# A change to a kernel

A Trainium2 kernel in Tile for eight cores. Each change is traced through the code before it is run; then its result is given, and at the end why.

## The inputs

From the reference program:

~~~python
kernel_name = 'mk_seq_postln_d1_jaxref_r4_ce2c85'
~~~

The reference program's inputs, by name, type and shape, before any split over the cores:

~~~text
L0_attn_x: bfloat16 [1, 4096, 256]
L0_attn_W_in: bfloat16 [1024, 256]
L0_attn_W_conv: bfloat16 [512, 1, 4]
L0_attn_b_conv: bfloat16 [512]
L0_attn_W_dt: bfloat16 [512, 512]
L0_attn_b_dt: bfloat16 [512]
L0_attn_W_B: bfloat16 [16, 512]
L0_attn_W_C: bfloat16 [16, 512]
L0_attn_A_log: bfloat16 [512, 16]
L0_attn_W_out: bfloat16 [256, 512]
L0_ffn_router_weight: bfloat16 [32, 256]
L0_ffn_e_score_bias: bfloat16 [32]
L0_ffn_gate_up_proj: bfloat16 [32, 256, 256]
L0_ffn_down_proj: bfloat16 [32, 256, 128]
L0_ffn_shared_gate_w: bfloat16 [256, 256]
L0_ffn_shared_up_w: bfloat16 [256, 256]
L0_ffn_shared_down_w: bfloat16 [256, 256]
~~~

## The kernel

This version passes the check below.

~~~python
from contextlib import nullcontext
import numpy as np
from concourse import mybir
import concourse.bass as bass
F = mybir.dt.float32
B = mybir.dt.bfloat16
ALU = mybir.AluOpType
AF = mybir.ActivationFunctionType
GROUPS = [list(range(8))]
NJ = 4
ALL = ("core_a", "core_b", "hbm")
def input_shard_spec():
    return {"L0_ffn_gate_up_proj": (ALL, None, None), "L0_ffn_down_proj": (ALL, None, None)}
def _consts():
    k = np.arange(128)
    ident = np.eye(128, dtype=np.float32)
    ysel = np.zeros((128, 4, 32), np.float32)
    for g in range(4):
        ysel[:, g, :] = (8 * g + k[:, None] // 16) == np.arange(32)[None, :]
    mask = np.ones((8, NJ), np.float32)
    mask[0, 0] = 0.0
    return ident, ysel.reshape(128, -1), mask
def _weave(main, sides):
    live = [[g, at, rate, 0.0] for g, at, rate in sides]
    for i, _ in enumerate(main):
        for s in live:
            if i >= s[1] and s[0] is not None:
                s[3] += s[2]
                while s[3] >= 1.0 and s[0] is not None:
                    s[3] -= 1.0
                    if next(s[0], "end") == "end":
                        s[0] = None
    rest = [s[0] for s in live if s[0] is not None]
    while rest:
        rest = [g for g in rest if next(g, "end") != "end"]
class _InOrder:
    def __init__(self, tc, eng):
        self.tc, self.eng, self.on = tc, eng, False
    def __getattr__(self, name):
        fn = getattr(self.eng, name)
        def call(*a, **k):
            r = fn(*a, **k)
            if self.on:
                self.tc.keep_in_program_order(r)
            return r
        return call
def kernel(tc, ins, outs):
    nc = tc.nc
    V, G, S, P = (_InOrder(tc, e) for e in (nc.vector, nc.gpsimd, nc.scalar, nc.tensor))
    Y = nc.sync
    I = {k.replace("L0_", ""): v for k, v in ins.items()}
    x = I["attn_x"]
    out = outs[0]
    ident_c, ysel_c, mask_c = _consts()
    ident_d = nc.inline_tensor(ident_c, name="c_ident")
    ysel_d = nc.inline_tensor(ysel_c, name="c_ysel")
    mask_d = nc.inline_tensor(mask_c, name="c_mask")
    with (
        tc.sbuf_pool(name="w", bufs=1) as wp,
        tc.sbuf_pool(name="st", bufs=2) as st,
        tc.sbuf_pool(name="fr", bufs=1) as fr,
        tc.sbuf_pool(name="sc", bufs=3) as sc,
        tc.sbuf_pool(name="bk", bufs=1) as bk,
        tc.psum_pool(name="py", bufs=1) as py,
        tc.psum_pool(name="pm", bufs=5) as pm,
        tc.psum_pool(name="pa", bufs=2) as pa,
    ):
        wz = wp.tile([128, 128], B, name="wz")
        V.memset(wz[:], 0.0)
        wu = py.tile([128, 128], F, name="wu", tag="yp")
        for _ in range(40):
            P.matmul(wu[:], wz[:], wz[:], start=True, stop=True)
        identf = wp.tile([128, 128], F, name="identf")
        S.dma_start(out=identf[:], in_=ident_d[:])
        win_n = st.tile([128, 4, 256], B, name="win_n", tag="gn", bufs=2)
        wi = I["attn_W_in"][:, :].rearrange("(c p) h -> p c h", p=128)
        S.dma_start(out=win_n[:], in_=wi[:, 0:4])
        warm = wp.tile([128, 1], F, name="warm")
        S.activation(warm[:], wz[:, 0:1], AF.Tanh)
        pid = Y.partition_id()
        xn = wp.tile([128, NJ, 256], B, name="xn")
        x4 = x[0].rearrange("(j r p) h -> r p j h", j=NJ, r=8)
        xsrc = x4[bass.ds(pid, 1)].rearrange("a p j h -> (a p) j h")
        Y.dma_start(out=xn[:, 0:1], in_=xsrc[:, 0:1])
        xh = wp.tile([NJ, 3, 256], B, name="xh")
        xf = x[0]
        xm = xf.rearrange("(m i) h -> m i h", i=128)[:, 125:128, :]
        Y.dma_start(out=xh[1:NJ], in_=xm[bass.ds(pid + 7, 3, 8)])
        Y.dma_start(out=xh[0:1], in_=xf[bass.ds(((pid + 7) % 8) * 128 + 125, 3), :].unsqueeze(0))
        mk = wp.tile([NJ, 1], F, name="mk")
        Y.dma_start(out=mk[:], in_=mask_d[bass.ds(pid, 1), :].rearrange("a p -> p a"))
        Y.dma_start(out=xn[:, 1:NJ], in_=xsrc[:, 1:NJ])
        wconv = wp.tile([128, 4, 4], B, name="wconv")
        S.dma_start(out=wconv[:], in_=I["attn_W_conv"][:, 0, :].rearrange("(b p) k -> p b k", p=128))
        wdt_n = st.tile([128, 4, 512], B, name="wdt_n", tag="gn4", bufs=1)
        S.dma_start(out=wdt_n[:], in_=I["attn_W_dt"][:, :].rearrange("(c p) h -> p c h", p=128))
        brow = wp.tile([1, 2, 512], B, name="brow")
        Y.dma_start(out=brow[:, 0, :], in_=I["attn_b_conv"][:].unsqueeze(0))
        Y.dma_start(out=brow[:, 1, :], in_=I["attn_b_dt"][:].unsqueeze(0))
        wbc_n = st.tile([32, 512], B, name="wbc_n", bufs=1)
        Y.dma_start(out=wbc_n[0:16, :], in_=I["attn_W_B"][:, :])
        Y.dma_start(out=wbc_n[16:32, :], in_=I["attn_W_C"][:, :])
        alog = wp.tile([8, 128], B, name="alog")
        al = I["attn_A_log"][:, :].flatten().rearrange("(b s a q) -> s b a q", b=4, s=8, a=2)
        for a_ in range(2):
            Y.dma_start(out=alog[4 * a_:4 * a_ + 4, :], in_=al[bass.ds(pid, 1), :, a_, :].rearrange("s b q -> (s b) q"))
        winz_n = st.tile([128, 4, 256], B, name="winz_n", tag="gn", bufs=2)
        Y.dma_start(out=winz_n[:], in_=wi[:, 4:8])
        ident = wp.tile([128, 128], B, name="ident")
        V.tensor_copy(ident[:], identf[:])
        ev = [0]
        def evac(dst, src):
            ev[0] += 1
            if ev[0] % 2:
                V.tensor_copy(dst, src)
            else:
                S.copy(dst, src)
        def tbank():
            return pm.tile([128, 8, 128], B, name="tb", tag="mm")
        winT = wp.tile([128, 2, 2, 512], B, name="winT")
        def prep_win(half, src):
            t = tbank()
            for k in range(2):
                for c in range(4):
                    P.transpose(t[:, 4 * k + c, :], src[:, c, 128 * k:128 * k + 128], ident[:])
            t = t[:].rearrange("p (k c) m -> p k c m", k=2)
            o = winT[:, half].rearrange("p k (c m) -> p k c m", c=4)
            S.copy(o[:, :, 0:2], t[:, :, 0:2])
            (S.copy if half else V.tensor_copy)(o[:, :, 2:4], t[:, :, 2:4])
        xT = wp.tile([128, 2, NJ, 131], B, name="xT")
        def prep_x(j0, j1):
            t = tbank()
            for j in range(j0, j1):
                for k in range(2):
                    P.transpose(t[:, 4 * k + j, :], xn[:, j, 128 * k:128 * k + 128], ident[:])
            V.tensor_copy(xT[:, :, j0:j1, 3:131], t[:].rearrange("p (k j) m -> p k j m", k=2)[:, :, j0:j1])
        prep_x(0, 1)
        prep_win(0, win_n)
        def widen(parts):
            t = pm.tile([128, 4, 128], F, name="tw", tag="mm")
            for slot, part in enumerate(parts):
                n = part.shape[0]
                P.matmul(t[:, slot, :], part, ident[0:n, :], start=True, stop=True)
            return t
        V.tensor_scalar(xh[:], xh[:], mk[:], None, ALU.mult)
        for k in range(2):
            t = widen([xh[:, i, 128 * k:128 * k + 128] for i in range(3)])
            evac(xT[:, k, :, 0:3], t[:, 0:3, 0:NJ].rearrange("p i j -> p j i"))
        wcf = wp.tile([128, 4, 4], F, name="wcf")
        V.tensor_copy(wcf[:], wconv[:])
        dg = wp.tile([128, 4, 4, 128], B, name="dg")
        for b in range(4):
            for k in range(4):
                (V if k < 2 else G).tensor_scalar(dg[:, b, k, :], ident[:], wcf[:, b, k:k + 1], None, ALU.mult)
        wdtT = wp.tile([128, 4, 512], B, name="wdtT")
        wbcT = wp.tile([128, 4, 2, 8, 16], B, name="wbcT")
        def prep_front():
            for cc in range(2):
                t = tbank()
                for c2 in range(2):
                    for o in range(4):
                        ci = 2 * cc + c2
                        P.transpose(t[:, 4 * c2 + o, :], wdt_n[:, o, 128 * ci:128 * ci + 128], ident[:])
                evac(wdtT[:, 2 * cc:2 * cc + 2, :].rearrange("p c (o m) -> p (c o) m", o=4), t[:])
            t = widen([wbc_n[:, 128 * c:128 * c + 128] for c in range(4)])
            for i in range(2):
                (V.tensor_copy if i else S.copy)(wbcT[:, :, i], t[:, 0:4, 16 * i:16 * i + 16].unsqueeze(2).to_broadcast([128, 4, 8, 16]))
        V.tensor_scalar(brow[:, 1, :], brow[:, 1, :], 2.0, None, ALU.mult)
        ones1 = wp.tile([1, 128], B, name="ones1")
        V.memset(ones1[:], 1.0)
        mhalf = wp.tile([128, 1], F, name="mhalf")
        V.memset(mhalf[:], -0.5)
        aneg = wp.tile([128, 8], F, name="aneg")
        def prep_late():
            t = widen([alog[:]])
            S.activation(aneg[:], t[:, 0, 0:8], AF.Exp)
            V.tensor_scalar(aneg[:], aneg[:], -1.0, None, ALU.mult)
        last = {"exp": None, "silu": None}
        def after(ins):
            return tc.issue_after(ins) if ins is not None else nullcontext()
        recvs, bcs = [], []
        recv2 = fr.tile([128, 2, 8, 128], F, name="recv2")
        def front(j):
            xi2 = fr.tile([128, 2, 4, 131], B, name="xi2", tag="xi2")
            xi_hi, xi_lo = xi2[:, 0], xi2[:, 1]
            for b2 in range(2):
                ps = pm.tile([128, 2, 256], F, name="xi_ps", tag="mm")
                for b in range(2):
                    bb = 2 * b2 + b
                    for k in range(2):
                        P.matmul(ps[:, b, 0:131], winT[:, 0, k, 128 * bb:128 * bb + 128], xT[:, k, j, :],
                                 start=(k == 0), stop=(k == 1))
                S.copy(xi_hi[:, 2 * b2:2 * b2 + 2, :], ps[:, :, 0:131])
                V.tensor_tensor(xi_lo[:, 2 * b2:2 * b2 + 2, :], ps[:, :, 0:131], xi_hi[:, 2 * b2:2 * b2 + 2, :], ALU.subtract)
            yield
            if j == 0:
                prep_x(1, NJ)
                prep_front()
            ca = pm.tile([128, 4, 128], F, name="ca", tag="mm")
            for b in range(4):
                P.matmul(ca[:, b, :], brow[:, 0, 128 * b:128 * b + 128], ones1[:], start=True, stop=False)
                for q, xi in enumerate((xi_hi, xi_lo)):
                    for k in range(4):
                        P.matmul(ca[:, b, :], dg[:, b, k, :], xi[:, b, k:k + 128], start=False, stop=(q == 1 and k == 3))
            if j == 0:
                for _ in range(30):
                    P.matmul(wu[:], wz[:], wz[:], start=True, stop=True)
            th = fr.tile([128, 4, 128], F, name="th", tag="xi2")
            with after(last["exp"] if j == 1 else None):
                S.activation(th[:], ca[:], AF.Tanh, scale=0.5)
            yield
            u2 = fr.tile([128, 4, 128], F, name="u2")
            V.scalar_tensor_tensor(u2[:], th[:], 1.0, ca[:], ALU.add, ALU.mult)
            uh = fr.tile([128, 4, 128], B, name="uh")
            ul = fr.tile([128, 4, 128], B, name="ul")
            V.tensor_copy(uh[:], u2[:])
            (G if j else V).tensor_tensor(ul[:], u2[:], uh[:], ALU.subtract)
            yield
            dtp = pm.tile([128, 4, 128], F, name="dtp", tag="mm")
            for b in range(4):
                P.matmul(dtp[:, b, :], brow[:, 1, 128 * b:128 * b + 128], ones1[:], start=True, stop=False)
                for q, uu in enumerate((uh, ul)):
                    for c in range(4):
                        P.matmul(dtp[:, b, :], wdtT[:, c, 128 * b:128 * b + 128], uu[:, c, :], start=False, stop=(q == 1 and c == 3))
            pay = fr.tile([128, 2, 4, 128], F, name="pay")
            S.activation(pay[:, 0], dtp[:], AF.Softplus, scale=0.5)
            bcp = pm.tile([128, 2, 128], F, name="bcp", tag="mm")
            for i in range(2):
                for q, uu in enumerate((uh, ul)):
                    for c in range(4):
                        P.matmul(bcp[:, i, :], wbcT[:, c, i].rearrange("p d n -> p (d n)"), uu[:, c, :], start=(q == 0 and c == 0), stop=(q == 1 and c == 3))
            bcm = fr.tile([128, 2, 128], F, name="bcm")
            S.copy(bcm[:], bcp[:])
            yield
            V.scalar_tensor_tensor(pay[:, 1], u2[:], 0.125, pay[:, 0], ALU.mult, ALU.mult)
            if j == 0:
                prep_late()
            made[j] = (pay, bcm)
            yield
        made = {}
        def send(j):
            pay, bcm = made.pop(j)
            recv = recv2[64 * (j % 2):64 * (j % 2) + 64]
            bce = fr.tile([128, 8, 256], F, name="bce", bufs=2)
            with tc.collective(replica_groups=GROUPS, shared_outs=[recv, bce[:]], sems=3, stream="f") as cc:
                s0, s1, s2 = cc.sems
                n0 = cc.remote_dma_broadcast_einops(recv[:, 0], pay[:, 0], remote_sem=s0, rearrange="R (S p) b f -> S (b p) R f")
                n2 = cc.remote_dma_broadcast_einops(recv[:, 1], pay[:, 1], remote_sem=s2, rearrange="R (S p) b f -> S (b p) R f")
                n1 = cc.remote_dma_broadcast_einops(bce[:], bcm[:].rearrange("p i f -> p (i f)"), remote_sem=s1, repeat="R p f -> S p R f")
                cc.wait_inc(s0, n0, acquire=[recv[:, 0]])
                cc.wait_inc(s2, n2, acquire=[recv[:, 1]])
                cc.wait_inc(s1, n1, acquire=[bce[:]])
            recvs.append(recv)
            bcs.append(bce)
            yield
        hl = [wp.tile([128, 8], F, name=f"hl{i}") for i in range(2)]
        yrs = []
        UNITS = [(j, (0, 1)) for j in range(NJ)]
        PIECES = [(u, g, hf) for u, (j, hfs) in enumerate(UNITS) for g in (0, 4, 1, 5, 2, 6, 3, 7) for hf in hfs]
        def load(i):
            u, g, hf = PIECES[i]
            j = UNITS[u][0]
            rr = slice(4 * hf, 4 * hf + 4)
            dw = sc.tile([128, 2, 512], F, name="dw", bufs=8)
            for k in range(2):
                src = recvs[j][8 * g:8 * g + 8, k, rr, :].rearrange("p r f -> p (r f)")
                Y.dma_start(out=dw[:, k, :], in_=src.unsqueeze(1).to_broadcast([8, 16, 512]))
            ac = 4 * (g % 2) + g // 2
            if True:
                last["exp"] = S.activation(dw[:, 0, :], dw[:, 0, :], AF.Exp, scale=aneg[:, ac:ac + 1]).ins
            return dw
        def on_pool(i):
            return i >= 16 and i % 4 == 3
        def mul(i, dw):
            u, g, hf = PIECES[i]
            d1 = dw[:, 1, :].rearrange("p (r f) -> p r f", r=4)
            bc = bcs[UNITS[u][0]][:].rearrange("p r (k f) -> p r k f", k=2)
            (G if on_pool(i) else V).tensor_tensor(d1, d1, bc[:, 4 * hf:4 * hf + 4, 0, :], ALU.mult)
        ysel = wp.tile([128, 4, 32], F, name="ysel")
        Y.dma_start(out=ysel[:], in_=ysel_d[:, :].rearrange("p (a m) -> p a m", m=32))
        def scan():
            n = len(PIECES)
            ahead = [load(i) for i in range(5)]
            for i in range(4):
                if i < 2 or on_pool(i):
                    mul(i, ahead[i])
            hcs, due = [], []
            for i, (u, g, hf) in enumerate(PIECES):
                j, hfs = UNITS[u]
                nt = 64 * len(hfs)
                rr = slice(4 * hf, 4 * hf + 4)
                if i + 5 < n:
                    ahead.append(load(i + 5))
                if i + 4 < n and on_pool(i + 4):
                    mul(i + 4, ahead[i + 4])
                if i + 2 < n and not on_pool(i + 2):
                    mul(i + 2, ahead[i + 2])
                dw = ahead[i]
                if g == 0 and hf == hfs[0]:
                    yp = py.tile([128, 512], F, name="yp", tag="yp")
                    ysb = sc.tile([64, 8, nt], F, name="ysb", tag="ysb", bufs=1)
                if hf == hfs[0]:
                    init = hl[(u + 1) % 2][:, g:g + 1] if u else 0.0
                h = sc.tile([128, 512], F, name="h", bufs=3)
                V.tensor_tensor_scan(h[:], dw[:, 0, :], dw[:, 1, :], init, ALU.mult, ALU.add)
                init = h[:, 511:512]
                bc = bcs[j][:].rearrange("p r (k f) -> p r k f", k=2)
                hC = sc.tile([128, 512], F, name="hC", bufs=5)
                G.tensor_tensor(hC[:].rearrange("p (r f) -> p r f", r=4), h[:].rearrange("p (r f) -> p r f", r=4), bc[:, rr, 1, :], ALU.mult)
                if hf == hfs[-1] and u < len(UNITS) - 1:
                    G.tensor_copy(hl[u % 2][:, g:g + 1], h[:, 511:512])
                hcs.append((g, hf, hC))
                if len(hcs) == 4:
                    for g_, hf_, hC_ in hcs:
                        r0 = 64 * hf_ + 32 * (g_ // 4)
                        P.matmul(yp[r0:r0 + 32, :], ysel[:, g_ % 4, :], hC_[:], start=(g_ % 4 == 0), stop=(g_ % 4 == 3))
                    hcs = []
                if due and i == due[0][0]:
                    due.pop(0)[1]()
                if g == 7 and hf == hfs[-1]:
                    ends = unit_end(u, yp, ysb)
                    due += [(i + 1, ends[0]), (i + 2, ends[1])]
                yield
            for _, fn in due:
                fn()
        def unit_end(u, yp, ysb):
            def copy():
                S.copy(ysb[:, 0:4, :], yp[0:64, :].rearrange("p (r f) -> p r f", r=4))
                S.copy(ysb[:, 4:8, :], yp[64:128, :].rearrange("p (r f) -> p r f", r=4))
            def send():
                yr = bk.tile([128, 4, 128], F, name="yr", tag="yr", bufs=1)
                with tc.collective(replica_groups=GROUPS, shared_outs=[yr[:]], sems=1, stream="y") as cc:
                    (s0,) = cc.sems
                    n0 = cc.remote_dma_broadcast_einops(yr[:], ysb[:], remote_sem=s0, rearrange="R (b p) S f -> S (R p) b f", sizes={"p": 16})
                    cc.wait_inc(s0, n0, acquire=[yr[:]])
                yrs.append(yr)
            return copy, send
        wall = [wp.tile([128, 8, 768], B, name=f"wall{e}") for e in range(4)]
        wsh = wp.tile([128, 2, 768], B, name="wsh")
        woutT = wp.tile([128, 4, 256], B, name="woutT")
        rT = wp.tile([128, 2, 128], B, name="rT")
        ebias = wp.tile([128, 32], F, name="ebias")
        def prep_moe():
            gn = st.tile([128, 4, 2, 256], B, name="gn", tag="gn4", bufs=1)
            Y.dma_start(out=gn[:], in_=I["ffn_gate_up_proj"][:, :, :].rearrange("e (c p) h -> p e c h", p=128))
            dn = st.tile([128, 4, 2, 128], B, name="dn", tag="gn", bufs=2)
            Y.dma_start(out=dn[:], in_=I["ffn_down_proj"][:, :, :].rearrange("e (c p) i -> p e c i", p=128))
            prep_win(1, winz_n)
            wout_n = st.tile([128, 2, 512], B, name="wout_n", tag="gn", bufs=2)
            Y.dma_start(out=wout_n[:], in_=I["attn_W_out"][:, :].rearrange("(c p) h -> p c h", p=128))
            rt_n = st.tile([32, 256], B, name="rt_n", bufs=1)
            Y.dma_start(out=rt_n[:], in_=I["ffn_router_weight"][:, :])
            ebias_b = st.tile([128, 32], B, name="ebias_b", bufs=1)
            Y.dma_start(out=ebias_b[:], in_=I["ffn_e_score_bias"][:].partition_broadcast(128))
            sd_n = st.tile([128, 2, 256], B, name="sd_n", tag="wbc_n", bufs=1)
            Y.dma_start(out=sd_n[:], in_=I["ffn_shared_down_w"][:, :].rearrange("(c p) h -> p c h", p=128))
            own = st.tile([128, 4, 768], B, name="own", bufs=1)
            yield
            def own_copy(e):
                t = tbank()
                for c in range(2):
                    for k in range(2):
                        P.transpose(t[:, 2 * c + k, :], gn[:, e, c, 128 * k:128 * k + 128], ident[:])
                    P.transpose(t[:, 4 + c, :], dn[:, e, c, :], ident[:])
                S.copy(own[:, e, :], t[:, 0:6, :].rearrange("p q m -> p (q m)"))
            def own_send(e):
                with tc.collective(replica_groups=GROUPS, shared_outs=[wall[e][:]], sems=1, stream="w") as cc:
                    (s0,) = cc.sems
                    n0 = cc.remote_dma_broadcast_einops(wall[e][:], own[:, e, :], remote_sem=s0, repeat="R p f -> S p R f")
                    cc.wait_inc(s0, n0, acquire=[wall[e][:]])
            own_copy(0)
            yield
            own_copy(1)
            own_send(0)
            yield
            own_copy(2)
            yield
            own_copy(3)
            sg_n = st.tile([128, 2, 2, 256], B, name="sg_n", tag="gn4", bufs=1)
            Y.dma_start(out=sg_n[:, 0], in_=I["ffn_shared_gate_w"][:, :].rearrange("(c p) h -> p c h", p=128))
            Y.dma_start(out=sg_n[:, 1], in_=I["ffn_shared_up_w"][:, :].rearrange("(c p) h -> p c h", p=128))
            yield
            t = tbank()
            for b in range(4):
                for c in range(2):
                    P.transpose(t[:, 2 * b + c, :], wout_n[:, c, 128 * b:128 * b + 128], ident[:])
            S.copy(woutT[:].rearrange("p b (c m) -> p (b c) m", c=2), t[:])
            t = widen([rt_n[:, 128 * k:128 * k + 128] for k in range(2)])
            S.copy(rT[:], t[:, 0:2, :])
            V.tensor_copy(ebias[:], ebias_b[:])
            yield
            own_send(1)
            yield
            t = tbank()
            for i in range(2):
                for c in range(2):
                    for k in range(2):
                        P.transpose(t[:, 4 * i + 2 * c + k, :], sg_n[:, c, i, 128 * k:128 * k + 128], ident[:])
            S.copy(wsh[:, :, 0:512], t[:].rearrange("p (e q) m -> p e (q m)", e=2))
            t = tbank()
            for i in range(2):
                for c in range(2):
                    P.transpose(t[:, 2 * i + c, :], sd_n[:, c, 128 * i:128 * i + 128], ident[:])
            S.copy(wsh[:, :, 512:768], t[:, 0:4, :].rearrange("p (e q) m -> p e (q m)", e=2))
            yield
            yield
            own_send(2)
            yield
            yield
            own_send(3)
            yield
        def ln_stats(r, nt):
            stt = bk.tile([nt, 6], F, name="bst", tag="bst")
            V.bn_stats(stt[:], r[:])
            mv = bk.tile([nt, 2], F, name="bmv", tag="bmv")
            V.bn_aggr(mv[:], stt[:])
            ve = bk.tile([nt, 1], F, name="ve", tag="ve")
            V.tensor_scalar(ve[:], mv[:, 1:2], 1e-5, None, ALU.add)
            rs = bk.tile([nt, 1], F, name="rs", tag="rs")
            G.tensor_tensor(rs[:], ve[:], mhalf[0:nt], ALU.pow)
            return mv, rs
        def ln_apply(r, st_, o):
            mv, rs = st_
            V.tensor_scalar(o[:], r[:], mv[:, 0:1], rs[:], ALU.subtract, ALU.mult)
        def back_z(u):
            j, hfs = UNITS[u]
            nt = 64 * len(hfs)
            xTu = xT[:, :, j, 3:131]
            zp = pm.tile([128, 4, nt], F, name="zp", tag="mm")
            for b in range(4):
                for k in range(2):
                    P.matmul(zp[:, b, :], winT[:, 1, k, 128 * b:128 * b + 128], xTu[:, k], start=(k == 0), stop=(k == 1))
            tz = bk.tile([128, 4, nt], F, name="tz", tag="tz", bufs=1)
            S.activation(tz[:], zp[:], AF.Tanh, scale=0.5)
            yield
            sz = st.tile([128, 4, nt], F, name="sz", tag="gn", bufs=2)
            V.scalar_tensor_tensor(sz[:], tz[:], 1.0, zp[:], ALU.add, ALU.mult)
            szs[u] = sz
            yield
        szs = {}
        def back(u):
            j, hfs = UNITS[u]
            nt = 64 * len(hfs)
            xnu = xn[:, j, :]
            final = u == len(UNITS) - 1
            yr, sz = yrs[u], szs[u]
            g2 = bk.tile([128, 4, nt], F, name="g2", tag="tz", bufs=1)
            V.tensor_tensor(g2[:], yr[:], sz[:], ALU.mult)
            gh = bk.tile([128, 4, nt], B, name="gh", tag="gh")
            gl = bk.tile([128, 4, nt], B, name="gl", tag="gl")
            S.copy(gh[:], g2[:])
            yield
            V.tensor_tensor(gl[:], g2[:], gh[:], ALU.subtract)
            op = pa.tile([nt, 256], F, name="op", tag="acc")
            n = 0
            for gg in (gh, gl):
                for b in range(4):
                    P.matmul(op[:], gg[:, b, :], woutT[:, b, :], start=(n == 0), stop=(n == 7))
                    n += 1
            yield
            r = bk.tile([nt, 256], F, name="r", tag="r", bufs=2)
            V.scalar_tensor_tensor(r[:], op[:], 0.5, xnu, ALU.mult, ALU.add)
            ln1 = ln_stats(r, nt)
            yield
            yield
            x1 = bk.tile([nt, 256], F, name="x1", tag="x1", bufs=2)
            ln_apply(r, ln1, x1)
            xtp = pm.tile([128, 2, nt], F, name="xtp", tag="mm")
            for k in range(2):
                P.transpose(xtp[:, k, :], x1[:, 128 * k:128 * k + 128], identf[0:nt, 0:nt])
            xth = bk.tile([128, 2, nt], B, name="xth", tag="xth", bufs=2)
            xtl = bk.tile([128, 2, nt], B, name="xtl", tag="xtl", bufs=2)
            yield
            S.copy(xth[:], xtp[:])
            yield
            V.tensor_tensor(xtl[:], xtp[:], xth[:], ALU.subtract)
            lgw = pm.tile([nt, 128], F, name="lg", tag="mm")
            lg = lgw[:, 0:32]
            n = 0
            for xx in (xth, xtl):
                for k in range(2):
                    P.matmul(lgw[:], xx[:, k, :], rT[:, k, :], start=(n == 0), stop=(n == 3))
                    n += 1
            yield
            ORDER = (0, 1, 2, 3, 4, 5, 6, 7, 8)
            live = {}
            def stage_a(i):
                q = ORDER[i]
                ne = 4 if q < 8 else 2
                W = wall[q // 2][:, 4 * (q % 2):4 * (q % 2) + 4] if q < 8 else wsh
                gp = pm.tile([128, 4, nt], F, name="gp", tag="mm")
                up = pm.tile([128, 4, nt], F, name="up", tag="mm")
                for c, pt in enumerate((gp, up)):
                    for e in range(ne):
                        for k in range(2):
                            o_ = 256 * c + 128 * k
                            P.matmul(pt[:, e, :], W[:, e, o_:o_ + 128], xth[:, k, :], start=(k == 0), stop=(k == 1))
                if final and i >= 3:
                    tu = sc.tile([128, 2, 4, nt], B, name="tul", tag="hC" if i < 8 else "h", bufs=5 if i < 8 else 3)
                else:
                    tu = bk.tile([128, 3, 4, nt], B, name="tu", bufs=3)
                S.activation(tu[:, 0, 0:ne], gp[:, 0:ne], AF.Silu if final else AF.Copy)
                if not final:
                    S.activation(tu[:, 2, 0:ne], gp[:, 0:ne], AF.Tanh, scale=0.5)
                    S.activation(tu[:, 1, 0:ne], up[:, 0:ne], AF.Copy, scale=0.5)
                elif final and i > 3 and i % 2:
                    V.tensor_copy(tu[:, 1, 0:ne], up[:, 0:ne])
                else:
                    S.copy(tu[:, 1, 0:ne], up[:, 0:ne])
                live[i] = (q, ne, W, tu)
            def stage_w(i):
                q, ne, W, tu = live[i]
                if q < 8:
                    (G if i % 4 else V).tensor_tensor(tu[:, 1], tu[:, 1], wbc[:, q], ALU.mult)
            def stage_m(i):
                q, ne, W, tu = live[i]
                V.tensor_tensor(tu[:, 0, 0:ne], tu[:, 0, 0:ne], tu[:, 1, 0:ne], ALU.mult)
                if not final:
                    V.tensor_tensor(tu[:, 2, 0:ne], tu[:, 2, 0:ne], tu[:, 0, 0:ne], ALU.mult)
            def stage_c(i):
                q, ne, W, tu = live.pop(i)
                halves = (0,) if final else (0, 2)
                for v in halves:
                    for e in range(ne):
                        P.matmul(acc[:], tu[:, v, e, :], W[:, e, 512:768], start=(i == 0 and v == 0 and e == 0),
                                 stop=(i == 8 and v == halves[-1] and e == ne - 1))
            def small(name, w=1):
                return bk.tile([nt, w], F, name=name, tag=name, bufs=2)
            mx = small("mx")
            V.reduce_max(mx[:], lg, axis=mybir.AxisListType.X)
            nmx = small("nmx")
            V.tensor_scalar(nmx[:], mx[:], -1.0, None, ALU.mult)
            pe_ = small("pe_", 32)
            sm = small("sm")
            S.activation(pe_[:], lg, AF.Exp, bias=nmx[:], accum_out=sm[:])
            stage_a(0)
            yield
            rc = small("rc")
            V.reciprocal(rc[:], sm[:])
            co = small("co", 32)
            V.scalar_tensor_tensor(co[:], pe_[:], rc[:], ebias[0:nt, :], ALU.mult, ALU.add)
            t8 = small("t8", 8)
            V.max(t8[:], co[:])
            ws = small("ws", 32)
            wsum = small("wsum")
            V.scalar_tensor_tensor(ws[:], co[:], t8[:, 5:6], pe_[:], ALU.is_ge, ALU.mult, accum_out=wsum[:])
            V.tensor_scalar(wsum[:], wsum[:], rc[:], 1e-12, ALU.mult, ALU.max)
            rw = small("rw")
            V.reciprocal(rw[:], wsum[:])
            wb = bk.tile([nt, 32], B, name="wb", tag="wb")
            V.tensor_scalar(wb[:], ws[:], rw[:], rc[:], ALU.mult, ALU.mult)
            stage_a(1)
            if final:
                stage_a(2)
                stage_a(3)
            yield
            wtp = pm.tile([32, nt], B, name="wtp", tag="mm")
            P.transpose(wtp[:], wb[:], ident[0:nt, 0:nt])
            wt = bk.tile([32, nt], B, name="wt", tag="wt")
            S.copy(wt[:], wtp[:])
            wbc = st.tile([128, 8, 4, 128], B, name="wbc", tag="own", bufs=1)
            def spread(q):
                wps = pm.tile([128, 4, nt], F, name="wps", tag="mm")
                for r_ in range(4):
                    ex = 4 * (4 * (q % 2) + r_) + q // 2
                    P.matmul(wps[:, r_, :], ident[0:32, ex:ex + 1].to_broadcast([32, 128]), wt[:], start=True, stop=True)
                return wps
            if not final:
                stage_a(2)
            yield
            acc = pa.tile([nt, 256], F, name="acc", tag="acc")
            if final:
                for i in range(4, 9):
                    stage_a(i)
                    yield
                for i in range(9):
                    stage_m(i)
                    q, ne, W, tu = live[i]
                    if q < 8:
                        wps = spread(q)
                        V.tensor_tensor(tu[:, 0], tu[:, 0], wps[:], ALU.mult)
                    stage_c(i)
                    yield
            else:
                for q in range(8):
                    S.copy(wbc[:, q], spread(q)[:])
                    if q in (2, 4):
                        stage_w(q // 2 - 1)
                    if q % 2:
                        yield
                for i in range(9):
                    stage_m(i)
                    stage_c(i)
                    if i + 3 < 9:
                        stage_a(i + 3)
                    if i + 2 < 9:
                        stage_w(i + 2)
                    yield
            r2 = bk.tile([nt, 256], F, name="r2", tag="r", bufs=2)
            V.tensor_tensor(r2[:], acc[:], x1[:], ALU.add)
            ln2 = ln_stats(r2, nt)
            yield
            yield
            o = bk.tile([nt, 256], B, name="o", tag="o")
            ln_apply(r2, ln2, o)
            yield
            og = st.tile([nt, 8, 256], B, name="og", tag="gn4", bufs=1)
            with tc.collective(replica_groups=GROUPS, shared_outs=[og[:]], sems=1, stream="o") as cc:
                (s0,) = cc.sems
                n0 = cc.remote_dma_broadcast_einops(og[:], o[:], remote_sem=s0, repeat="R p f -> S p R f")
                cc.wait_inc(s0, n0, acquire=[og[:]])
            t0 = 1024 * j + 512 * hfs[0]
            Y.dma_start(out=out[0, t0:t0 + 8 * nt, :].rearrange("(r p) h -> p r h", r=8), in_=og[:])
            yield
        for _ in front(0):
            pass
        for _ in send(0):
            pass
        sides = [(front(1), 0, 1.0), (send(1), 6, 1.0), (prep_moe(), 2, 0.6)]
        for j in range(2, NJ):
            sides += [(front(j), 16 * (j - 2) + 9, 0.7), (send(j), 16 * (j - 1), 1.0)]
        sides += [(back_z(u), 16 * u + 10, 0.5) for u in range(NJ)]
        sides += [(back(u), 16 * (u + 1) + 3, 1.0) for u in range(NJ - 1)]
        sides.append((back(NJ - 1), 64, 1.0))
        _weave(scan(), sides)
~~~

## The check

Each version is built for the chip and then run in the instruction-level simulator with its race detector on. The run must end, and the outputs must be finite and agree with the reference within bounds. A version can fail by a data race, a semaphore race, a deadlock, NaN or inf, wrong values, a read of memory that it has not written, or a refusal by the build. The simulator fills memory that was never written with NaN and refuses most reads of bytes that still belong to an earlier tile. Tile gives a tile its slot at its first write; tiles of one tag take their slots in the order in which the code first writes them, while other ready work may be reordered; a deadlock over slots is found when the kernel is built.

## Change 1, to the kernel above

~~~diff
--- before.py
+++ after.py
@@ -1,4 +1,5 @@
 from contextlib import nullcontext
+import ml_dtypes
 import numpy as np
 from concourse import mybir
 import concourse.bass as bass
@@ -17,9 +18,12 @@
     ysel = np.zeros((128, 4, 32), np.float32)
     for g in range(4):
         ysel[:, g, :] = (8 * g + k[:, None] // 16) == np.arange(32)[None, :]
+    sel = np.zeros((128, 8, 128), np.float32)
+    for g in range(8):
+        sel[:, g, :] = (k[:, None] % 64) == (8 * g + k[None, :] // 16)
     mask = np.ones((8, NJ), np.float32)
     mask[0, 0] = 0.0
-    return ident, ysel.reshape(128, -1), mask
+    return ident, ysel.reshape(128, -1), sel.reshape(128, -1).astype(ml_dtypes.bfloat16), mask
 def _weave(main, sides):
     live = [[g, at, rate, 0.0] for g, at, rate in sides]
     for i, _ in enumerate(main):
@@ -51,9 +55,10 @@
     I = {k.replace("L0_", ""): v for k, v in ins.items()}
     x = I["attn_x"]
     out = outs[0]
-    ident_c, ysel_c, mask_c = _consts()
+    ident_c, ysel_c, sel_c, mask_c = _consts()
     ident_d = nc.inline_tensor(ident_c, name="c_ident")
     ysel_d = nc.inline_tensor(ysel_c, name="c_ysel")
+    sel_d = nc.inline_tensor(sel_c, name="c_sel")
     mask_d = nc.inline_tensor(mask_c, name="c_mask")
     with (
         tc.sbuf_pool(name="w", bufs=1) as wp,
@@ -62,8 +67,9 @@
         tc.sbuf_pool(name="sc", bufs=3) as sc,
         tc.sbuf_pool(name="bk", bufs=1) as bk,
         tc.psum_pool(name="py", bufs=1) as py,
-        tc.psum_pool(name="pm", bufs=5) as pm,
-        tc.psum_pool(name="pa", bufs=2) as pa,
+        tc.psum_pool(name="pd", bufs=2) as pd,
+        tc.psum_pool(name="pm", bufs=4) as pm,
+        tc.psum_pool(name="pa", bufs=1) as pa,
     ):
         wz = wp.tile([128, 128], B, name="wz")
         V.memset(wz[:], 0.0)
@@ -104,6 +110,8 @@
         al = I["attn_A_log"][:, :].flatten().rearrange("(b s a q) -> s b a q", b=4, s=8, a=2)
         for a_ in range(2):
             Y.dma_start(out=alog[4 * a_:4 * a_ + 4, :], in_=al[bass.ds(pid, 1), :, a_, :].rearrange("s b q -> (s b) q"))
+        sel = wp.tile([128, 8, 128], B, name="sel")
+        Y.dma_start(out=sel[:], in_=sel_d[:, :].rearrange("p (g m) -> p g m", g=8))
         winz_n = st.tile([128, 4, 256], B, name="winz_n", tag="gn", bufs=2)
         Y.dma_start(out=winz_n[:], in_=wi[:, 4:8])
         ident = wp.tile([128, 128], B, name="ident")
@@ -179,7 +187,6 @@
         def after(ins):
             return tc.issue_after(ins) if ins is not None else nullcontext()
         recvs, bcs = [], []
-        recv2 = fr.tile([128, 2, 8, 128], F, name="recv2")
         def front(j):
             xi2 = fr.tile([128, 2, 4, 131], B, name="xi2", tag="xi2")
             xi_hi, xi_lo = xi2[:, 0], xi2[:, 1]
@@ -223,7 +230,9 @@
                     for c in range(4):
                         P.matmul(dtp[:, b, :], wdtT[:, c, 128 * b:128 * b + 128], uu[:, c, :], start=False, stop=(q == 1 and c == 3))
             pay = fr.tile([128, 2, 4, 128], F, name="pay")
+            pays = fr.tile([128, 2, 2, 4, 128], B, name="pays")
             S.activation(pay[:, 0], dtp[:], AF.Softplus, scale=0.5)
+            S.copy(pays[:, 0, 0], pay[:, 0])
             bcp = pm.tile([128, 2, 128], F, name="bcp", tag="mm")
             for i in range(2):
                 for q, uu in enumerate((uh, ul)):
@@ -233,22 +242,29 @@
             S.copy(bcm[:], bcp[:])
             yield
             V.scalar_tensor_tensor(pay[:, 1], u2[:], 0.125, pay[:, 0], ALU.mult, ALU.mult)
+            (G if j else V).tensor_tensor(pays[:, 1, 0], pay[:, 0], pays[:, 0, 0], ALU.subtract)
+            yield
+            V.tensor_copy(pays[:, 0, 1], pay[:, 1])
+            (G if j else V).tensor_tensor(pays[:, 1, 1], pay[:, 1], pays[:, 0, 1], ALU.subtract)
+            made[j] = (pays, bcm)
             if j == 0:
                 prep_late()
-            made[j] = (pay, bcm)
             yield
         made = {}
         def send(j):
-            pay, bcm = made.pop(j)
-            recv = recv2[64 * (j % 2):64 * (j % 2) + 64]
+            pays, bcm = made.pop(j)
+            recv = fr.tile([128, 2, 8, 128], B, name="recv", bufs=2)
             bce = fr.tile([128, 8, 256], F, name="bce", bufs=2)
-            with tc.collective(replica_groups=GROUPS, shared_outs=[recv, bce[:]], sems=3, stream="f") as cc:
+            with tc.collective(replica_groups=GROUPS, shared_outs=[recv[:], bce[:]], sems=3, stream="f") as cc:
                 s0, s1, s2 = cc.sems
-                n0 = cc.remote_dma_broadcast_einops(recv[:, 0], pay[:, 0], remote_sem=s0, rearrange="R (S p) b f -> S (b p) R f")
-                n2 = cc.remote_dma_broadcast_einops(recv[:, 1], pay[:, 1], remote_sem=s2, rearrange="R (S p) b f -> S (b p) R f")
+                n = [0, 0]
+                for k in range(2):
+                    for q in range(2):
+                        n[k] += cc.remote_dma_broadcast_einops(recv[64 * q:64 * q + 64, k], pays[:, q, k], remote_sem=(s0, s2)[k],
+                                                               rearrange="R (S p) b f -> S (b p) R f")
                 n1 = cc.remote_dma_broadcast_einops(bce[:], bcm[:].rearrange("p i f -> p (i f)"), remote_sem=s1, repeat="R p f -> S p R f")
-                cc.wait_inc(s0, n0, acquire=[recv[:, 0]])
-                cc.wait_inc(s2, n2, acquire=[recv[:, 1]])
+                cc.wait_inc(s0, n[0], acquire=[recv[:, 0]])
+                cc.wait_inc(s2, n[1], acquire=[recv[:, 1]])
                 cc.wait_inc(s1, n1, acquire=[bce[:]])
             recvs.append(recv)
             bcs.append(bce)
@@ -257,33 +273,34 @@
         yrs = []
         UNITS = [(j, (0, 1)) for j in range(NJ)]
         PIECES = [(u, g, hf) for u, (j, hfs) in enumerate(UNITS) for g in (0, 4, 1, 5, 2, 6, 3, 7) for hf in hfs]
+        def spread_rows(i, k):
+            u, g, hf = PIECES[i]
+            ps = pd.tile([128, 512], F, name="sp")
+            P.matmul(ps[:], sel[:, g, :], recvs[UNITS[u][0]][:, k, 4 * hf:4 * hf + 4, :].rearrange("p r f -> p (r f)"), start=True, stop=True)
+            return ps
         def load(i):
+            g = PIECES[i][1]
+            ps = spread_rows(i, 0)
+            dA = sc.tile([128, 512], F, name="dA", bufs=7)
+            ac = 4 * (g % 2) + g // 2
+            last["exp"] = S.activation(dA[:], ps[:], AF.Exp, scale=aneg[:, ac:ac + 1]).ins
+            return dA
+        def mul(i):
             u, g, hf = PIECES[i]
-            j = UNITS[u][0]
-            rr = slice(4 * hf, 4 * hf + 4)
-            dw = sc.tile([128, 2, 512], F, name="dw", bufs=8)
-            for k in range(2):
-                src = recvs[j][8 * g:8 * g + 8, k, rr, :].rearrange("p r f -> p (r f)")
-                Y.dma_start(out=dw[:, k, :], in_=src.unsqueeze(1).to_broadcast([8, 16, 512]))
-            ac = 4 * (g % 2) + g // 2
-            if True:
-                last["exp"] = S.activation(dw[:, 0, :], dw[:, 0, :], AF.Exp, scale=aneg[:, ac:ac + 1]).ins
-            return dw
-        def on_pool(i):
-            return i >= 16 and i % 4 == 3
-        def mul(i, dw):
-            u, g, hf = PIECES[i]
-            d1 = dw[:, 1, :].rearrange("p (r f) -> p r f", r=4)
+            ps = spread_rows(i, 1)
+            dB = sc.tile([128, 512], F, name="dB", bufs=4)
             bc = bcs[UNITS[u][0]][:].rearrange("p r (k f) -> p r k f", k=2)
-            (G if on_pool(i) else V).tensor_tensor(d1, d1, bc[:, 4 * hf:4 * hf + 4, 0, :], ALU.mult)
+            V.tensor_tensor(dB[:].rearrange("p (r f) -> p r f", r=4), ps[:].rearrange("p (r f) -> p r f", r=4), bc[:, 4 * hf:4 * hf + 4, 0, :], ALU.mult)
+            return dB
         ysel = wp.tile([128, 4, 32], F, name="ysel")
         Y.dma_start(out=ysel[:], in_=ysel_d[:, :].rearrange("p (a m) -> p a m", m=32))
         def scan():
             n = len(PIECES)
-            ahead = [load(i) for i in range(5)]
-            for i in range(4):
-                if i < 2 or on_pool(i):
-                    mul(i, ahead[i])
+            ahead, dbs = [], []
+            for i in range(5):
+                ahead.append(load(i))
+                if i < 2:
+                    dbs.append(mul(i))
             hcs, due = [], []
             for i, (u, g, hf) in enumerate(PIECES):
                 j, hfs = UNITS[u]
@@ -291,18 +308,15 @@
                 rr = slice(4 * hf, 4 * hf + 4)
                 if i + 5 < n:
                     ahead.append(load(i + 5))
-                if i + 4 < n and on_pool(i + 4):
-                    mul(i + 4, ahead[i + 4])
-                if i + 2 < n and not on_pool(i + 2):
-                    mul(i + 2, ahead[i + 2])
-                dw = ahead[i]
+                if i + 2 < n:
+                    dbs.append(mul(i + 2))
                 if g == 0 and hf == hfs[0]:
                     yp = py.tile([128, 512], F, name="yp", tag="yp")
                     ysb = sc.tile([64, 8, nt], F, name="ysb", tag="ysb", bufs=1)
                 if hf == hfs[0]:
                     init = hl[(u + 1) % 2][:, g:g + 1] if u else 0.0
                 h = sc.tile([128, 512], F, name="h", bufs=3)
-                V.tensor_tensor_scan(h[:], dw[:, 0, :], dw[:, 1, :], init, ALU.mult, ALU.add)
+                V.tensor_tensor_scan(h[:], ahead[i][:], dbs[i][:], init, ALU.mult, ALU.add)
                 init = h[:, 511:512]
                 bc = bcs[j][:].rearrange("p r (k f) -> p r k f", k=2)
                 hC = sc.tile([128, 512], F, name="hC", bufs=5)
@@ -451,7 +465,7 @@
             S.copy(gh[:], g2[:])
             yield
             V.tensor_tensor(gl[:], g2[:], gh[:], ALU.subtract)
-            op = pa.tile([nt, 256], F, name="op", tag="acc")
+            op = pm.tile([nt, 256], F, name="op", tag="mm")
             n = 0
             for gg in (gh, gl):
                 for b in range(4):
@@ -616,10 +630,9 @@
             pass
         for _ in send(0):
             pass
-        sides = [(front(1), 0, 1.0), (send(1), 6, 1.0), (prep_moe(), 2, 0.6)]
-        for j in range(2, NJ):
-            sides += [(front(j), 16 * (j - 2) + 9, 0.7), (send(j), 16 * (j - 1), 1.0)]
+        sides = [(front(1), 0, 1.0), (send(1), 7, 1.0), (prep_moe(), 2, 1.0)]
+        sides += [(front(2), 9, 1.0), (send(2), 16, 1.0), (front(3), 17, 1.0), (send(3), 32, 1.0)]
         sides += [(back_z(u), 16 * u + 10, 0.5) for u in range(NJ)]
-        sides += [(back(u), 16 * (u + 1) + 3, 1.0) for u in range(NJ - 1)]
+        sides += [(back(u), 16 * (u + 1) + 4, 1.4) for u in range(NJ - 1)]
         sides.append((back(NJ - 1), 64, 1.0))
         _weave(scan(), sides)
~~~

### Trace

1. Hunks in the diff's order.
- `_consts` adds `sel`, [128, 8, 128], as bf16, with a DRAM constant `c_sel` and an SBUF tile `sel` loaded by `Y`.
- PSUM pools become py 1, pd 2, pm 4, pa 1.
- `recv2` is removed. `recv` becomes a bf16 tile with two slots.
- `front` adds `pays` (bf16 high and low parts), one more yield, and a later `prep_late`.
- `send` issues four payload broadcasts, two on `s0` and two on `s2`.
- `load`/`mul` replace the DMA row broadcast with a matmul into `pd`, then `dA` (7 slots) and `dB` (4). Pool no longer does any `mul`.
- `op` moves from `pa` to tag "mm".
- The side schedule changes.

2. Constant. `sel[k,g,m] = (k % 64) == 8g + m//16`. For g=0, m=17 the ones stand at k=1 and k=65. For g=7, m=127 they stand at k=63 and 127. The removed DMA repeated rows 8g..8g+7 sixteen times each, so output row m was row 8g + m//16. The matmul gives the same row, high plus low, provided rows 64..127 hold the low part. The `Y` load is bf16 to bf16 of [128, 1024], so no cast on a hardware queue arises.

3. PSUM space. 1+2+4+1 = 8 banks. `sp` is [128,512] fp32, 2 KiB, exactly one bank. `op` is 1 KiB and fits a "mm" slot.

4. SBUF space. `dw` gave 8 × 4 = 32 KiB; `dA` and `dB` take 14 + 8 = 22. `recv` takes 2 × 4 = 8, equal to `recv2`. `pays` adds 4 and `sel` 2. The total falls by 4 KiB.

5. `pays` writers. Shape [128, q, k, 4, 128]. `S.copy(pays[:, 0, 0], pay[:, 0])` writes high of dt; `pays[:, 1, 0]` is dt minus that; `tensor_copy(pays[:, 0, 1], pay[:, 1])` writes high of w; `pays[:, 1, 1]` its low part. All four quarters are written before `made[j]`. Pool touches only SBUF operands there. Is the split accurate enough? Two bf16 parts carry about 16 bits, and `uh`/`ul` split `u2` likewise. Products by 1 and 0 are exact and fp32 PSUM adds them, so the error is near 1e-5 relative.

6. `send`. The source `pays[:, q, k]` is [128,4,128]; with R=8, S=8, p=16, the target is (b p)=64 by R=8 by f=128, which is `recv[64q:64q+64, k]`. Can `s0` release readers after only one of its two broadcasts? `n[0]` sums both counts before `cc.wait_inc(s0, n[0], acquire=[recv[:, 0]])`, so any interleaving must reach the full total. `s2` is the same with `n[1]`, and `bce` keeps `s1`. `shared_outs=[recv[:], bce[:]]` covers all the bytes written. The Trainium skill does not say how these helpers are lowered.

7. Is `made[j]` set before each pop? `front` sets it in its sixth next. front(1) from i=0 at rate 1: i=5, send(1) at 7. front(2) from 9: i=14, send(2) at 16. front(3) from 17: i=22, send(3) at 32. `pays` has one slot: front(2) writes it at i=12, after send(1); front(3) at i=20, after send(2).

8. `recv` and `bce` slots. send(2) reuses slot 0 after main trip 16. The last readers of unit 0 are load(15) at i=10, mul(15) at i=13 and the `hC` product at i=15, all traced earlier. send(3) at 32 follows mul(31) at i=29 and `hC` 31 at i=31. First uses: load(16) at i=11 after 7; load(32) at i=27 after 16; load(48) at i=43 after 32. No `recvs[j]` index runs ahead of its append.

9. Scan trips. Before trip 0: loads 0..4, muls 0, 1. Trip 0 adds load 5, mul 2, then scans `ahead[0]`, `dbs[0]`. Trip 30: load 35, mul 32. Trip 63: neither. Live `dA` is at most i..i+5, six of 7; live `dB` i..i+2, three of 4. `sp` tiles are each read at once by an Exp or a multiply, so two slots suffice in written order. Could an Exp wait on a full `dA` ring and block the scan feeding it? load(i+5) needs scan i-2, whose inputs were written earlier. That chain runs backwards only.

10. Operand legality. The Exp reads PSUM and writes SBUF. The multiply has one PSUM input, `ps`, and one SBUF input; the PSUM page's zero-read warning concerns two PSUM inputs. The removed Pool variant would have hit PSUM, but `mul` now always uses `V`. Each spread matmul has start and stop, K=128, N=512, in its own bank, so no accumulation group shares it. Tile orders the PE write against readers of the same bank.

11. "mm" with four slots: does trace order ever need five live? `ca` lives from front's second to third step. `zp` lives i=16u+11 to 13. At i=11 `ca` of front(2) is read before `zp` appears. In back, `lg` plus `gp`, `up` makes three. In the tail, back(3)'s `op` at its step 2 meets back(2)'s step 18, one `gp`/`up` pair: three. Never five.

12. `pa` with one slot. `acc` lives in steps 15 to 24 of back(u). back(0) starts at i=20 at 1.4, reaching step 26 by i=38; back(1) starts at 36 and reaches step 15 only near i=46. At i=63 back(2) has done 16 steps; back(3) begins then, and its first `acc` write is in its step 16, when back(2) has finished.

13. One-slot `bst`, `bmv`, `ve`, `rs`. At i=38 back(0) runs step 26 (`ln_apply`) first among the sides, then back(1) runs step 3 (`ln_stats`). Narrow, but ordered; back(1) and back(2) have the same offset of 16. In the tail back(3) applies at its step 5 while back(2) is at 21, before its statistics at 24.

14. Remaining timing. yr(u) is traced at i=16u+17, read at 16u+20; yr(3) is made after the last trip, before back(3). `szs[u]` is set at 16u+13. `prep_moe` at rate 1 finishes its sends near i=14; `wbc` reuses `own` after that. `prep_late` still runs inside front(0), before the first `load` uses `aneg`. The `after(last["exp"])` edge at i=1 points to load 6, which needs nothing of front(1).

15. Weighing. No fault was found. The riskiest new access is the PE's read of all 128 partitions of `recv`, filled by two broadcasts per semaphore; the summed `n[k]` in `wait_inc` with `acquire=[recv[:, k]]` closes it. A slot cycle in the tightened pools is the residual risk. The forecast is a pass.

Verdict before the run: it passes the check (chance of passing: 86 in 100).

### Result

The version passed the check.

## Why change 1 passed

A near version deadlocked:

~~~text
concourse.bass_interp.DeadlockException: Deadlock detected!
Tile op_3085 (needed by I-3086, InstMatmult from kernel.py::46) is waiting for a slot of tag 'acc' of pool 'pa' (bufs=1); all of that tag's slots are held by acc_2859.
If the tiles on a line above must be live at the same time, raise bufs= for their tag or give some of them another tag.
Core 0, ins I-3087, InstMatmult from kernel.py::46 deadlocked waiting for instruction I-3086, InstMatmult from kernel.py::46 to start in instruction I-3087
Core 0, ins I-3088, InstMatmult from kernel.py::46 deadlocked waiting for instruction I-3087, InstMatmult from kernel.py::46 to start in instruction I-3088
[cut]
~~~

From that version to this one:

~~~diff
--- before.py
+++ after.py
@@ -466,5 +466,5 @@
             yield
             V.tensor_tensor(gl[:], g2[:], gh[:], ALU.subtract)
-            op = pa.tile([nt, 256], F, name="op", tag="acc")
+            op = pm.tile([nt, 256], F, name="op", tag="mm")
             n = 0
             for gg in (gh, gl):
~~~

The tight place is `pa`, now `bufs=1`. `acc` is first written in `back`'s step 15 and last read in step 24.

Between `back(0)` and `back(1)` a shared slot would have worked: at i=37 `back(0)` takes steps 24 and 25 before `back(1)` writes `op` in its step 2. The tail differs. `back(2)` has 12 trips at 1.4, so 16 steps by i=63. Then `_weave` steps the rest in turn, and `back(3)`'s step 2 follows `back(2)`'s step 18, with `acc` still open.

In the near version, `op` is `pa.tile([nt, 256], F, name="op", tag="acc")`. Its matmul waits for `acc`'s slot, while the matmuls that finish `acc` and the read that frees it are written later; that read first writes `back(2)`'s `r2`, which in tag "r" comes after `back(3)`'s `r`, and that `r` reads `op`. The message reports that `op_3085` waits, that `acc_2859` holds the only slot, and that I-3087 waits behind I-3086; that the last matmuls into `acc` come later is read from the code. The message does not name the units, but `back(1)` and `back(2)` have the same offset as `back(0)` and `back(1)`, so the written order leaves only `back(3)` and `back(2)`.

Here `op = pm.tile([nt, 256], F, name="op", tag="mm")` leaves `acc` alone in `pa`. `back(3)` first writes its own `acc` in step 16, after `back(2)` has ended. The kernel before the change was protected by `bufs=2`.

The rule, from the message and the code: a tile must not need a one-slot tag whose holder is freed only by work that has to follow that tile, through data or through the order in which a tag's tiles are first written.

The trace in hindsight. The forecast was right. Steps 11 and 12 decided it: `acc` in steps 15 to 24, `op` meeting `back(2)`'s step 18, and one `acc` at a time in `pa`. The trace did not say that these two facts together are why `op` had to leave `pa`; the near run shows it.

Step 11 has one overcount: "`lg` plus `gp`, `up` makes three". `lg` is last read by the Exp written before `stage_a(0)`, so two are needed; the limit of four stands either way.

The pass settles, at the build, the residual doubt about slot cycles and, in the simulator, that about the two broadcasts counted on each of `s0` and `s2`. Step 6 noted that the helpers' lowering is not stated. The chip was not run.

To carry over. When a PSUM pool is cut to one slot, list every tile of its tag and follow the woven generators through the drain loop at the end, where the step offset between two units differs from that in the main loop.
